# A change to a kernel

A Trainium2 kernel in raw Bass. Each change is traced through the code before it is run; then its result is given, and at the end why.

## The inputs

The reference program's inputs, by name, type and shape:

~~~text
x: float32 [1, 64, 128]
ctx_1024: float32 [1, 6272, 128]
L0_xattn_in_proj_weight: float32 [384, 128]
L0_xattn_in_proj_bias: float32 [384]
L0_xattn_out_proj_weight: float32 [128, 128]
L0_xattn_out_proj_bias: float32 [128]
L0_xattn_lambda_q1: float32 [4]
L0_xattn_lambda_k1: float32 [4]
L0_xattn_lambda_q2: float32 [4]
L0_xattn_lambda_k2: float32 [4]
L0_attn_w_q: float32 [128, 128]
L0_attn_w_k: float32 [128, 128]
L0_attn_w_v: float32 [128, 128]
L0_attn_w_o: float32 [128, 128]
L0_attn_rel_bias_table: float32 [32, 16]
L0_ffn_rw1: float32 [128, 512]
L0_ffn_rb1: float32 [512]
L0_ffn_rw2: float32 [512, 8]
L0_ffn_rb2: float32 [8]
L0_ffn_ew1: float32 [8, 128, 512]
L0_ffn_eb1: float32 [8, 512]
L0_ffn_ew2: float32 [8, 512, 128]
L0_ffn_eb2: float32 [8, 128]
~~~

## The kernel

This version passes the check below. Parts that the changes do not touch are left out, as marked.

~~~python
from contextlib import ExitStack
import numpy as np
import concourse.bass as bass
from concourse import mybir
F32 = mybir.dt.float32
F16 = mybir.dt.float16
U32 = mybir.dt.uint32
ALU = mybir.AluOpType
ACT = mybir.ActivationFunctionType
AX = mybir.AxisListType
P = 128
T = 64
S = 6272
D = 128
H = 16
HD = D // H
SUB = HD // 2
GROUPS = H // 2
GD = 2 * HD
BLK = 32
STK = 4 * GD
VW = HD + 1
KT = S // P
CHUNKS = 7
CK = S // CHUNKS
U = 2 * CHUNKS
UK = S // U
SCALE_IN = 16.0
MSCALE = SCALE_IN * SCALE_IN
MPAIR = float(np.array([MSCALE, MSCALE], np.float16).view(np.float32)[0])
EPS = 1e-5
LAMBDA_INIT = 0.8 - 0.6
E = 8
FH = 512
FC = FH // P
WSCALE = 16.0
N1 = FH + E * FH
N2 = E * FC * D
STAGE = 1024
N_BIAS = 6 * P
HALFROWS = 64
KROWS = 4 * HD
ROW0 = 32
MAX_ROW = (0, 96)
PAIRS = 13
NT = 4
COLS = 2 * T
RING = 3
PROBS = 8
KBUF = 3
CAUGHT_UP = 2
BIAS_AT = 4
SUMS_AT_ROW = (1, 2, 3, 4, 5, 6)
SUMS_AT = (11,)
UNITS_AT = ((1, 1, 1, 1, 1, 1, 2, 1, 1, 2, 1, 1), (1,) * 12, (0,) * 12)
VALUES_AT = ((0, 0, 0, 0, 2, 2, 1, 1, 1, 1, 1, 0), (2, 0, 1, 1, 1, 1, 1, 1, 1, 1, 1, 0), (2, 0, 1, 1, 1, 1, 1, 1, 1, 1, 1, 0))
SPLIT1 = 4 * CK
PER_SLOT = 2 * PAIRS + 1
LAST_E = PER_SLOT * GROUPS - 1
RING_BANK = []
for e in range(LAST_E + 1):
    RING_BANK.append(min((4, 5, 6) if e <= PER_SLOT * (GROUPS - 1) else (4, 5, 6, 2, 3),
                         key=lambda b: max([n for n in range(e) if RING_BANK[n] == b], default=b - 8)))
ORDER = [(x.rstrip("0123456789"), int(x.lstrip("kvmqx") or 0)) for x in (
    "k0 k1 x k2 q0 k3 q1 k4 k5 k6 m0 k7 m1 k8 v0 m2 k9 m3 k10 v1 m4 k11 m5 k12 v2 m6 k13 m7 v3 "
    "m8 v4 m9 v5 m10 v6 m11 v7 m12 v8 m13 v9 m14 m15").split()]
UNITS = [x for x in ORDER if x[0] in "kv"]
FIRST_PASS1 = sum(1 for x in ORDER[:ORDER.index(("m", 1))] if x[0] in "kv")
UNIT_BANK = []
for n in range(len(UNITS)):
    allowed = (4, 5, 6, 7) if UNITS[n][0] == "v" else (4, 5, 6, 2, 3) if n < 5 else (4, 5, 6)
    UNIT_BANK.append(min(allowed, key=lambda b: max([m for m in range(n) if UNIT_BANK[m] == b], default=-1)))
WARM = 8
V_BLOCKS = 10
LATE_V = [(40, 4), (44, 4), (48, 1)]
IDLE = (7, 4, 6, 4, 7, 18, 2, 3)
A_COLS = dict(x=D, ident=P, bk=1, bq=GROUPS, maskq=4, wk=D, wv=D, wq=GROUPS * STK)
A_FIRST = A_COLS["x"] + A_COLS["ident"] + 1 + GROUPS + 4
B_COLS = dict(sel=2 * VW, vb=1, bo=D, lamq=2 * SUB, lamk=2 * SUB, wo=D, awq=D, awk=D, awv=D, awo=2 * D,
              maskk=H // 2, maskh=2, tri=E * E, flip=P, rw2=FC * E, ident2=T)
D_COLS = dict(table=H, onehot=2 * T - 1, spread=E * T, biases=N_BIAS, ones=P, rb2=E)
def offsets(cols):
    out, at = {}, 0
    for k, n in cols.items():
        out[k] = (at, at + n)
        at += n
    return out, at
A_AT, A_N = offsets(A_COLS)
B_AT, B_N = offsets(B_COLS)
D_AT, D_N = offsets(D_COLS)
def perceiver_layer(nc, a_in, ctx_in, b_in, w1_in, w2_in, d_in, bias_scratch, kparts_dram, out):
    with ExitStack() as ctx:
        def sb(name, shape, dt=F32):
            return ctx.enter_context(nc.sbuf_tensor(name, shape, dt))
        def sem(name):
            return ctx.enter_context(nc.semaphore(name))
# ... lines 97 to 149 left out
        x1T = sb("x1T", [P, 2, T])
        qTs = sb("qTs", [P, 2, T])
        kbd = sb("kbd", [P, H // 2, T])
        vbd = sb("vbd", [P, H // 2, BLK])
        relT = sb("relT", [H, 2 * T - 1])
        relb = sb("relb", [P, H // 2, T])
        smx = sb("smx", [P, H // 2])
        ssub = sb("ssub", [P, H // 2, T])
        pT = sb("pT", [P, 4, 2, T])
        ssum = sb("ssum", [P, H // 2])
        rec2 = sb("rec2", [P, H // 2])
# ... lines 161 to 178 left out
        gdiag = sb("gdiag", [T, E, T])
        gall = ssub
        unscale = sb("unscale", [T, P])
        hs = kst[:, 0, 0:4 * 2 * 8 * T].rearrange("p (b m n) -> p b m n", b=4, m=2)
        gated = kbd
        ysum = sb("ysum", [P, 2, T])
        y = sb("y", [T, D])
        def a_(k):
            return wa[:, A_AT[k][0]:A_AT[k][1]]
        def b_(k, n=P):
            return wb[0:n, B_AT[k][0]:B_AT[k][1]]
        def d_(k, n):
            return wd[0:n, D_AT[k][0]:D_AT[k][1]]
        ident = a_("ident")
        p1 = ctx.enter_context(nc.psum_tensor("p1", [P, 2, 2, 512], F32))
        ring = ctx.enter_context(nc.psum_tensor("ring", [P, RING, 512], F32))
        acc = ctx.enter_context(nc.psum_tensor("acc", [P, 512], F32))
# ... lines 196 to 262 left out
        qT_done = sem("self_q_halves_done")
        pT0_done = sem("self_probsT_first_half")
        pT1_done = sem("self_probsT_second_half")
        qk_done = sem("self_qk_done")
        vbd_done = sem("self_v_done")
        sc_ps = sem("self_scores_in_psum")
        smx_done = sem("self_max_done")
        ssub_done = sem("self_shifted")
        sexp_done = sem("self_exp_done")
        pT_ps = sem("self_probsT_in_psum")
        pv_ps = sem("self_values_in_psum")
        ssum_done = sem("self_sums_done")
# ... lines 275 to 290 left out
        hs_done = sem("expert_hidden_done")
        eo_ps = sem("expert_out_in_psum")
        hl_done = sem("expert_hidden_low_done")
        gdiag_done = sem("gates_spread")
        gall_ps = sem("gates_in_psum")
        gall_done = sem("gates_on_all_partitions")
        gated_done = sem("gated_done")
        ysum_done = sem("mixture_summed")
        y_ps = sem("mixture_in_psum")
        y_done = sem("y_done")
        out_done = sem("out_written")
        rel_ps = sem("rel_in_psum")
        rel_sb = sem("rel_in_sbuf")
        rel_out = sem("rel_in_dram")
        rel_in = sem("rel_spread")
        block = ctx.enter_context(nc.Block())
        def entry(g, p, s):
            return PER_SLOT * g + 1 + 2 * p + s + (p == PAIRS - 1 and g < GROUPS - 1)
        def row_entry(g):
            return PER_SLOT * g - 2 if g else 0
        def stacked(g):
            return 32 * (g // KBUF + (g % KBUF == 2))
        def tiles_of(p):
            return range(NT * p, min(NT * p + NT, KT))
        def bank(i):
            return p1[:, i // 2, i % 2, :] if i < 4 else ring[:, i - 4, :] if i < 7 else acc[:, :]
        def rows(s):
            return slice(ROW0 + KROWS * s, ROW0 + KROWS * s + KROWS)
        def tile(s):
            return slice(HALFROWS * s, HALFROWS * s + HALFROWS)
        def by_rows(ap):
            return ap.rearrange("p (c s d a) -> p s d c a", c=2, s=2, a=2)
        po = bank(7)[:, 2 * COLS:2 * COLS + H * VW].rearrange("p (h v) -> p h v", h=H)
        x1_ps = bank(0)[0:T, 0:D]
        x2_ps = bank(4)[0:T, 2 * D:3 * D]
        y_bank = bank(5)[0:T, D:2 * D]
        sc = bank(6).rearrange("p (h k) -> p h k", h=H // 2)
        def q_psum(g0, g1):
            return bank(7 if g0 else 0)[:, T * g0:T * g1].rearrange("p (g t) -> p g t", g=g1 - g0)
        SPLITS = [(p, n, min(n + STAGE, total)) for p, total in enumerate((N1, N2)) for n in range(0, total, STAGE)]
        ALL_READ = LAST_E + 1
        def unit_read(engine, i):
            kind, u = UNITS[i]
            if kind == "v":
                engine.wait_ge(v_read, u + 1)
            elif u % 2 == 0:
                engine.wait_ge(klo_even, u // 2 + 1)
            else:
                engine.wait_ge(k_read, u + 1)
        def bank_read(engine, b, n=len(UNITS)):
            used = [i for i in range(n) if UNIT_BANK[i] == b]
            if used:
                unit_read(engine, used[-1])
        def sums(pe, g):
            pe.wait_ge(acc_saved, g + 1)
            for h in range(2):
                i = 2 * g + h
                last = pe.matmul(po[:, i, :], accs[:, g, COLS * h:COLS * h + COLS],
                                 b_("sel")[:, VW * h:VW * h + VW], start=False, stop=True, skip_group_check=True)
            return last
        def mixture_bias(pe, out, k, n0, n, start=True):
            pe.matmul(out[:, n0:n0 + n], bparts[:, P * k:P * k + P], spread16[:, n0:n0 + n], start=start, stop=False,
                      skip_group_check=True)
        def keep_clock(pe, n):
            for _ in range(n):
                pe.matmul(bank(3)[:, 0:P], warm[:, 0:P], warm[:, 0:P], start=True, stop=True)
        def add_to_bank(pe, out, x):
            pe.matmul(out, ident[0:T, 0:T], x, start=True, stop=False, skip_group_check=True)
        def split_products(pe, out, w, x):
            for wn in range(2):
                for xn_ in range(2):
                    last = pe.matmul(out, w(wn), x(xn_), start=False, stop=True, skip_group_check=True)
            return last
        def tail_pe(pe):
            sums(pe, GROUPS - 1).then_inc(po_ps, 1)
            pe.wait_ge(xbo_done, 1)
            add_to_bank(pe, x1_ps, xbo[:, :])
            keep_clock(pe, IDLE[0])
            pe.wait_ge(attn_done, 1)
            pe.matmul(bank(5)[:, 0:T], o2[:, :, :].rearrange("p h v -> p (h v)"), b_("ident2"), start=True,
                      stop=True).then_inc(attnT_ps, 1)
            keep_clock(pe, IDLE[1])
            pe.wait_ge(attnT_done, 1)
            pe.matmul(x1_ps, attnT[:, :], b_("wo"), start=False, stop=True, skip_group_check=True).then_inc(proj1_ps, 1)
            pe.wait_ge(ring_read, ALL_READ)
            pe.wait_ge(rel_in, 32)
            pe.matmul(bank(6), b_("flip"), relb[:, :, :].rearrange("p h k -> p (h k)"), start=True, stop=False,
                      skip_group_check=True)
            keep_clock(pe, IDLE[2])
            pe.wait_ge(xn_done, 2)
            pe.transpose(bank(5)[:, 0:T], xn[:, :], ident[0:T, 0:T]).then_inc(xnT_ps, 1)
            keep_clock(pe, IDLE[3])
            pe.wait_ge(xnT_done, 2)
            pe.matmul(bank(4)[:, 0:T], b_("awq"), x1T[:, 0, :], start=True, stop=True)
            pe.matmul(bank(2)[:, 0:T], b_("awk"), x1T[:, 0, :], start=True, stop=True).then_inc(qk_ps, 1)
            pe.wait_ge(x1_done, 1)
            pe.matmul(bank(7)[:, 0:D], x1T[:, :, :].rearrange("p a t -> p (a t)"), b_("awv"),
                      start=True, stop=True).then_inc(v_ps, 1)
            keep_clock(pe, IDLE[4])
            pe.wait_ge(qk_done, 1)
            pe.wait_ge(qT_done, 2)
            pe.matmul(bank(6), qTs[:, :, :].rearrange("p a t -> p (a t)"), kbd[:, :, :].rearrange("p h k -> p (h k)"),
                      start=False, stop=True, skip_group_check=True).then_inc(sc_ps, 1)
            add_to_bank(pe, x2_ps, x1[:, :])
            keep_clock(pe, IDLE[5])
            for n in range(4):
                if n % 2 == 0:
                    pe.wait_ge(sexp_done, n // 2 + 1)
                if n == 2:
                    pe.wait_ge(vbd_done, 2)
                last = pe.transpose(bank(5 + 2 * (n // 2))[:, P * (n % 2):P * (n % 2) + P],
                                    sexp[:, 2 * n:2 * n + 2, :].rearrange("p h k -> p (h k)"), ident)
                if n % 2 == 1:
                    last.then_inc(pT_ps, 1)
            keep_clock(pe, IDLE[6])
            for m in range(4):
                if m % 2 == 0:
                    pe.wait_ge((pT0_done, pT1_done)[m // 2], 1)
                for half in range(2):
                    last = pe.matmul(bank(4)[BLK * m:BLK * m + BLK, T * half:T * half + T], vbd[:, 4 * half + m, :],
                                     pT[:, m, half, :], start=(m >= 2 and half == 0), stop=True,
                                     skip_group_check=True)
            last.then_inc(pv_ps, 1)
            pe.wait_ge(rspread_done, 1)
            pe.transpose(bank(2)[:, 0:2 * T], rspread[:, :, :, :].rearrange("p m h v -> p (m h v)"),
                         ident).then_inc(recT_ps, 1)
            keep_clock(pe, IDLE[7])
            pe.wait_ge(attn2_done, 1)
            for half in range(2):
                last = pe.matmul(x2_ps, attn2[:, half, :], b_("awo")[:, D * half:D * half + D], start=False,
                                 stop=(half == 1), skip_group_check=True)
            last.then_inc(proj2_ps, 1)
            pe.wait_ge(biases_split, 1)
            mixture_bias(pe, bank(6), 4, 0, FC * T)
            for b in range(4):
                mixture_bias(pe, bank(b), b, 0, 8 * T)
            mixture_bias(pe, bank(7), 5, 0, E // 2 * T)
            mixture_bias(pe, bank(6), 5, E // 2 * T, E // 2 * T, start=False)
            pe.wait_ge(xn_done, 3)
            pe.transpose(bank(4)[:, 0:T], xn[:, :], ident[0:T, 0:T]).then_inc(xnT_ps, 1)
# ... lines 431 to 438 left out
            def expert_hidden(b):
                for n in range(8):
                    k = FH + (8 * b + n) * P
                    last = split_products(pe, bank(b)[:, T * n:T * n + T],
                                          lambda m: w1p[:, m, k:k + P], lambda m: x2T[:, m, :])
                last.then_inc(he_ps, 1)
            def expert_out(b):
                pe.wait_ge(hl_done, b + 1)
                for n in range(8):
                    e, f = 2 * b + n // FC, n % FC
                    k = (e * FC + f) * D
                    last = split_products(pe, bank(7 if e < E // 2 else 6)[:, T * e:T * e + T],
                                          lambda m: w2p[:, m, k:k + D], lambda m: hs[:, b, m, T * n:T * n + T])
                return last
            expert_hidden(0)
            pe.wait_ge(hr_done, 1)
            pe.matmul(bank(5)[0:T, 0:E], d_("ones", 1)[:, 0:T], d_("rb2", 1), start=False, stop=False,
                      skip_group_check=True)
            for f in range(FC):
                last = pe.matmul(bank(5)[0:T, 0:E], hr[:, f, :], b_("rw2")[:, E * f:E * f + E],
                                 start=False, stop=(f == FC - 1), skip_group_check=True)
            last.then_inc(lg_ps, 1)
            for b in range(1, 4):
                expert_hidden(b)
            expert_out(0)
            expert_out(1).then_inc(eo_ps, 1)
            pe.wait_ge(gdiag_done, 1)
            pe.wait_ge(unscale_set, 1)
            pe.matmul(bank(4), unscale[:, :], gdiag[:, :, :].rearrange("p e t -> p (e t)"), start=True,
                      stop=True).then_inc(gall_ps, 1)
            expert_out(2)
            expert_out(3).then_inc(eo_ps, 1)
            for half in range(2):
                pe.wait_ge(ysum_done, half + 1)
                last = pe.matmul(y_bank, ysum[:, half, :], ident, start=False, stop=(half == 1), skip_group_check=True)
            last.then_inc(y_ps, 1)
        def tail_act(act):
            act.wait_ge(ln_s, 4 + 1)
            nc.scalar.copy(x1[:, :], x1_ps).then_inc(x1_done, 1)
            act.wait_ge(qk_ps, 1)
            for half in range(2):
                nc.scalar.activation(qTs[:, half, :], bank(4)[:, 0:T], ACT.Copy,
                                     scale=b_("maskh")[:, half:half + 1]).then_inc(qT_done, 1)
            act.wait_ge(vbd_zero, 1)
            act.wait_ge(v_ps, 1)
            for h2 in range(2):
                r = T * h2
                nc.scalar.copy(vbd[r:r + T, :, HD * h2:HD * h2 + HD],
                               bank(7)[r:r + T, 0:D].rearrange("p (n h v) -> p n h v", h=2, v=HD)[:, :, h2, :]
                               ).then_inc(vbd_done, 1)
            for n in range(2):
                act.wait_ge(ssub_done, n + 1)
                nc.scalar.activation(sexp[:, 4 * n:4 * n + 4, :], ssub[:, 4 * n:4 * n + 4, :],
                                     ACT.Exp).then_inc(sexp_done, 1)
            act.wait_ge(pT_ps, 2)
            nc.scalar.copy(pT[:, 2:4, :, :].rearrange("p a b t -> p (a b t)"),
                           bank(7)[:, 0:2 * P]).then_inc(pT1_done, 1)
            act.wait_ge(recT_ps, 1)
            nc.scalar.copy(recT[:, :, :].rearrange("p a t -> p (a t)"), bank(2)[:, 0:2 * T]).then_inc(recT_done, 1)
            act.wait_ge(ln_s, 8 + 1)
            nc.scalar.copy(x2[:, :], x2_ps).then_inc(x2_done, 1)
            act.wait_ge(hr_ps, 1)
            nc.scalar.activation(hr[:, :, :].rearrange("p f t -> p (f t)"), bank(6)[:, 0:FC * T], ACT.Relu,
                                 scale=1.0 / WSCALE).then_inc(hr_done, 1)
            for b in range(4):
                act.wait_ge(he_ps, b + 1)
                nc.scalar.activation(hs[:, b, 0, :], bank(b), ACT.Relu).then_inc(hs_done, 1)
                if b == 1:
                    act.wait_ge(gate_s, 3)
                    nc.scalar.activation(lexp[:, :], lsub[:, :], ACT.Exp).then_inc(lexp_done, 1)
            act.wait_ge(gall_ps, 1)
            nc.scalar.copy(gall[:, :, :].rearrange("p e t -> p (e t)"), bank(4)).then_inc(gall_done, 1)
        def deviation(pool, n):
            pool.wait_ge(ln_s, 4 * n + 3)
            nc.gpsimd.tensor_tensor(rstd[:, :], veps[:, :], power[:, :], ALU.pow).then_inc(ln_s, 1)
        def layer_norm(dve, x_ps, x, x_done, n):
            nc.vector.bn_stats(stats[:, :], x_ps).then_inc(ln_s, 1)
            dve.wait_ge(ln_s, 4 * n + 1)
            nc.vector.bn_aggr(mv[:, :], stats[:, :]).then_inc(ln_s, 1)
            dve.wait_ge(ln_s, 4 * n + 2)
            nc.vector.tensor_scalar(veps[:, :], mv[:, 1:2], EPS, None, ALU.add).then_inc(ln_s, 1)
            dve.wait_ge(x_done, 1)
            dve.wait_ge(ln_s, 4 * n + 4)
            nc.vector.tensor_scalar(xn[:, :], x, mv[:, 0:1], rstd[:, 0:1],
                                    ALU.subtract, ALU.mult).then_inc(xn_done, 1)
        def tail_dve(dve):
            dve.wait_ge(po_ps, 1)
            nc.vector.reciprocal(rec[:, :], po[:, :, HD]).then_inc(norm_s, 1)
            dve.wait_ge(norm_s, 1)
            dve.wait_ge(coef_done, 2)
            nc.vector.scalar_tensor_tensor(out=o2[:, :, :], in0=po[:, :, 0:HD], scalar=coef[:, 0:1],
                                           in1=rec[:, :].unsqueeze(2).to_broadcast([P, H, HD]),
                                           op0=ALU.mult, op1=ALU.mult).then_inc(attn_done, 1)
            dve.wait_ge(attnT_ps, 1)
            nc.vector.tensor_scalar(attnT[:, :], bank(5)[:, 0:T], vbt[:, 0:1], None, ALU.add).then_inc(attnT_done, 1)
            dve.wait_ge(proj1_ps, 1)
            layer_norm(dve, x1_ps, x1[:, :], x1_done, 1)
            dve.wait_ge(xnT_ps, 2)
            nc.vector.tensor_copy(x1T[:, :, :],
                                  bank(5)[:, 0:T].unsqueeze(1).to_broadcast([P, 2, T])).then_inc(xnT_done, 1)
            dve.wait_ge(qk_ps, 1)
            nc.vector.tensor_tensor(kbd[:, :, :], bank(2)[:, 0:T].unsqueeze(1).to_broadcast([P, H // 2, T]),
                                    b_("maskk").unsqueeze(2).to_broadcast([P, H // 2, T]), ALU.mult).then_inc(qk_done, 1)
            dve.wait_ge(sc_ps, 1)
            nc.vector.tensor_reduce(smx[:, :], sc, AX.X, ALU.max).then_inc(smx_done, 1)
            dve.wait_ge(smx_done, 1)
            for n in range(2):
                heads = slice(4 * n, 4 * n + 4)
                nc.vector.tensor_tensor(ssub[:, heads, :], sc[:, heads, :],
                                        smx[:, heads].unsqueeze(2).to_broadcast([P, 4, T]),
                                        ALU.subtract).then_inc(ssub_done, 1)
            for n in range(2):
                dve.wait_ge(sexp_done, n + 1)
                nc.vector.tensor_reduce(ssum[:, 4 * n:4 * n + 4], sexp[:, 4 * n:4 * n + 4, :], AX.X,
                                        ALU.add).then_inc(ssum_done, 1)
                if n == 0:
                    dve.wait_ge(pT_ps, 1)
                    nc.vector.tensor_copy(pT[:, 0:2, :, :].rearrange("p a b t -> p (a b t)"),
                                          bank(5)[:, 0:2 * P]).then_inc(pT0_done, 1)
            dve.wait_ge(ssum_done, 2)
            nc.vector.reciprocal(rec2[:, :], ssum[:, :]).then_inc(rec2_done, 1)
            dve.wait_ge(rec2_done, 1)
            dve.wait_ge(rspread_zero, 1)
            nc.vector.tensor_copy(rspread[:, :, 0:2, :], rec2[:, :].rearrange("p (m h) -> p m h", h=2)
                                  .unsqueeze(3).to_broadcast([P, 4, 2, HD])).then_inc(rspread_done, 1)
            dve.wait_ge(pv_ps, 1)
            dve.wait_ge(recT_done, 1)
            nc.vector.tensor_tensor(attn2[:, :, :].rearrange("p a t -> p (a t)"), bank(4)[:, 0:2 * T],
                                    recT[:, :, :].rearrange("p a t -> p (a t)"), ALU.mult).then_inc(attn2_done, 1)
            dve.wait_ge(proj2_ps, 1)
            layer_norm(dve, x2_ps, x2[:, :], x2_done, 2)
            dve.wait_ge(xnT_ps, 3)
            nc.vector.tensor_copy(x2T[:, 0, :], bank(4)[:, 0:T]).then_inc(xnT_done, 1)
            dve.wait_ge(xnT_done, 3)
            nc.vector.tensor_tensor(x2T[:, 1, :], bank(4)[:, 0:T], x2T[:, 0, :], ALU.subtract).then_inc(xnT_done, 1)
            def low_hidden(b):
                dve.wait_ge(hs_done, b + 1)
                nc.vector.scalar_tensor_tensor(out=hs[:, b, 1, :], in0=bank(b), scalar=0.0, in1=hs[:, b, 0, :],
                                               op0=ALU.max, op1=ALU.subtract).then_inc(hl_done, 1)
            dve.wait_ge(lg_ps, 1)
            nc.vector.tensor_copy(lg[:, :], bank(5)[0:T, 0:E]).then_inc(gate_s, 1)
            dve.wait_ge(gate_s, 1)
            nc.vector.tensor_reduce(lmx[:, :], lg[:, :], AX.X, ALU.max).then_inc(gate_s, 1)
            dve.wait_ge(gate_s, 2)
            nc.vector.tensor_scalar(lsub[:, :], lg[:, :], lmx[:, 0:1], None, ALU.subtract).then_inc(gate_s, 1)
            other = lg[:, :].unsqueeze(1).to_broadcast([T, E, E])
            own = lg[:, :].unsqueeze(2).to_broadcast([T, E, E])
            nc.vector.tensor_tensor(gt[:, :, :], other, own, ALU.is_gt).then_inc(gate_s, 1)
            nc.vector.tensor_tensor(eq[:, :, :], other, own, ALU.is_equal).then_inc(gate_s, 1)
            dve.wait_ge(gate_s, 5)
            nc.vector.tensor_tensor(eqt[:, :, :].rearrange("p a b -> p (a b)"), eq[:, :, :].rearrange("p a b -> p (a b)"),
                                    b_("tri", T), ALU.mult).then_inc(gate_s, 1)
            dve.wait_ge(gate_s, 6)
            nc.vector.tensor_tensor(ahead[:, :, :], gt[:, :, :], eqt[:, :, :], ALU.add).then_inc(gate_s, 1)
            dve.wait_ge(gate_s, 7)
            nc.vector.tensor_reduce(rank[:, :], ahead[:, :, :], AX.X, ALU.add).then_inc(gate_s, 1)
            low_hidden(0)
            dve.wait_ge(gate_s, 8)
            dve.wait_ge(lexp_done, 1)
            nc.vector.scalar_tensor_tensor(out=sel2[:, :], in0=rank[:, :], scalar=2.0, in1=lexp[:, :],
                                           op0=ALU.is_lt, op1=ALU.mult).then_inc(gate_s, 1)
            dve.wait_ge(gate_s, 9)
            nc.vector.tensor_reduce(den[:, :], sel2[:, :], AX.X, ALU.add).then_inc(gate_s, 1)
            dve.wait_ge(gate_s, 10)
            nc.vector.reciprocal(rden[:, :], den[:, :]).then_inc(gate_s, 1)
            low_hidden(1)
            dve.wait_ge(gate_s, 11)
            nc.vector.scalar_tensor_tensor(
                out=gdiag[:, :, :], in0=sel2[:, :].unsqueeze(2).to_broadcast([T, E, T]), scalar=rden[:, 0:1],
                in1=ident[0:T, 0:T].unsqueeze(1).to_broadcast([T, E, T]), op0=ALU.mult, op1=ALU.mult
            ).then_inc(gdiag_done, 1)
            for b in range(2, 4):
                low_hidden(b)
            dve.wait_ge(gall_done, 1)
            for n in range(2):
                half = slice(E // 2 * n, E // 2 * n + E // 2)
                dve.wait_ge(eo_ps, n + 1)
                nc.vector.tensor_tensor(gated[:, half, :].rearrange("p e t -> p (e t)"),
                                        bank(7 - n)[:, E // 2 * T * n:E // 2 * T * (n + 1)],
                                        gall[:, half, :].rearrange("p e t -> p (e t)"), ALU.mult).then_inc(gated_done, 1)
                dve.wait_ge(gated_done, n + 1)
                nc.vector.tensor_reduce(ysum[:, n, :], gated[:, half, :].rearrange("p e t -> p t e"), AX.X,
                                        ALU.add).then_inc(ysum_done, 1)
            dve.wait_ge(y_ps, 1)
            nc.vector.tensor_copy(y[:, :], y_bank).then_inc(y_done, 1)
        def load_context(engine, c):
            engine.dma_start(ctxT[:, CK * c:CK * c + CK], ctx_in[:, CK * c:CK * c + CK]).then_inc(ctx_in_s[c], 16)
        @block.sync
        def _(sp):
            def stack_part(g, a, k0, k1, keys, done):
                dst = kst[ROW0 + a:ROW0 + 2 * KROWS:2, g % KBUF, k0:k1]
                src = keys[GD * g:GD * g + GD, a, k0:k1].unsqueeze(1).to_broadcast([GD, 2, k1 - k0])
                sp.dma_start(dst, src).then_inc(done, 16)
            def spread_keys(n):
                k0, k1 = SPLIT1 * n, (SPLIT1, S)[n]
                sp.dma_start(kparts_dram[:, :, k0:k1], kparts[:, :, k0:k1]).then_inc(k_out[n], 16)
            A_WV, A_WQ = A_AT["wv"][0], A_AT["wq"][0]
# ... lines 636 to 669 left out
            for half in range(2):
                src = bass.AP(bias_scratch.tensor, bias_scratch.offset + half * (H // 2) * n,
                              [[1, T], [n, H // 2], [1, T]])
                sp.dma_start(relb[T * half:T * half + T, :, :], src).then_inc(rel_in, 16)
            sp.wait_ge(y_done, 1)
            sp.dma_start(out, y[:, :]).then_inc(out_done, 16)
            sp.wait_ge(out_done, 16)
        @block.gpsimd
        def _(pool):
# ... lines 679 to 687 left out
            for u in range(1, U, 2):
                n = u // 2
                k = slice(UK * u, UK * u + UK)
                pool.wait_ge(k_read, u + 1)
                nc.gpsimd.tensor_copy(kparts[:, 0, k], kf[:, n % 2, :]).then_inc(khi_odd, 1)
# ... lines 693 to 696 left out
            nc.gpsimd.tensor_tensor(
                qraw[:, 1:GROUPS, :].rearrange("p g (a t) -> p g a t", a=2),
                qpart[:, 1:GROUPS, :].unsqueeze(2).to_broadcast([P, GROUPS - 1, 2, T]),
                msub[:, :].unsqueeze(1).unsqueeze(3).to_broadcast([P, GROUPS - 1, 2, T]),
                ALU.mult).then_inc(q_done, 1)
            nc.gpsimd.memset(kst[:, 2, :].bitcast(F32), MPAIR).then_inc(kst_set[2], 1)
            nc.gpsimd.memset(vall[:, :, :, :].rearrange("p t g (h v) -> p (t g h) v", v=VW)[:, :, HD:VW],
# ... lines 704 to 714 left out
            def load(n):
                p, k0, k1 = SPLITS[n]
                pool.dma_start(stage[:, n % 2, 0:k1 - k0], (w1_in, w2_in)[p][:, k0:k1]).then_inc(w_in[n % 2], 16)
            load(0)
            load(1)
            for n, (p, k0, k1) in enumerate(SPLITS):
                part = (w1p, w2p)[p]
                w = stage[:, n % 2, 0:k1 - k0]
                pool.wait_ge(w_in[n % 2], 16 * (n // 2 + 1))
                nc.gpsimd.tensor_scalar(w, w, WSCALE, None, ALU.mult).then_inc(w_scaled, 1)
                pool.wait_ge(w_scaled, n + 1)
                nc.gpsimd.tensor_copy(part[:, 0, k0:k1], w).then_inc(w_high, 1)
# ... lines 727 to 731 left out
            nb = N_BIAS - D
            both, low = slice(0, 2 * BLK), slice(BLK, 2 * BLK)
            pool.wait_ge(d_in_s, 16)
            pool.wait_ge(w_split, len(SPLITS))
            nc.gpsimd.memset(bparts[:, :].bitcast(U32), 0).then_inc(bias_s, 1)
            nc.gpsimd.memset(spread16[:, :].bitcast(U32), 0).then_inc(bias_s, 1)
            nc.gpsimd.tensor_scalar(bscaled[:, 0:nb], d_("biases", 2 * BLK)[:, 0:nb], WSCALE, None,
                                    ALU.mult).then_inc(bias_s, 1)
            nc.gpsimd.tensor_scalar(bscaled[:, nb:N_BIAS], d_("biases", 2 * BLK)[:, nb:N_BIAS], WSCALE ** 2, None,
                                    ALU.mult).then_inc(bias_s, 1)
            pool.wait_ge(bias_s, 4)
            nc.gpsimd.tensor_copy(spread16[both, :], d_("spread", 2 * BLK)).then_inc(bias_s, 1)
# ... lines 744 to 750 left out
        @block.scalar
        def _(act):
            for c in range(2):
                load_context(act, c)
            act.wait_ge(table_in, 1)
            nc.scalar.activation(spare[:, :], spare[:, :], ACT.Exp)
            def save_values(t0, nt, src):
                dst = vall[:, t0:t0 + nt, :, :].rearrange("p t g (h v) -> p t (g h) v", v=VW)[:, :, :, 0:HD]
                nc.scalar.copy(dst, src.rearrange("p (t h v) -> p t h v", t=nt, v=HD)).then_inc(v_read, 1)
            act.wait_ge(wk_done, 2)
            for kind, u in ORDER:
                if kind in "kv":
                    i = UNITS.index((kind, u))
                    act.wait_ge(unit_full, i + 1)
                if kind == "k" and u % 2 == 0:
                    nc.scalar.activation(kparts[:, 0, UK * u:UK * u + UK], bank(UNIT_BANK[i])[:, 0:UK],
                                         ACT.Identity, bias=bk16[:, :]).then_inc(k_read, 1)
                elif kind == "k":
                    if u >= 4:
                        act.wait_ge(klo_odd, u // 2 - 1)
                    nc.scalar.activation(kf[:, u // 2 % 2, :], bank(UNIT_BANK[i])[:, 0:UK],
                                         ACT.Identity, bias=bk16[:, :]).then_inc(k_read, 1)
                elif kind == "v":
                    save_values(NT * u, NT, bank(UNIT_BANK[i]))
                elif (kind, u) == ("q", 1):
                    act.wait_ge(q_ps, 2)
                    act.wait_ge(qmask, 3)
                    nc.scalar.activation(qlow[:, 1:GROUPS, :], q_psum(1, GROUPS), ACT.Copy,
                                         scale=mlow16[:, 0:1]).then_inc(q_low, 1)
            def max_row(g):
                act.wait_ge(ring_full, row_entry(g) + 1)
                nc.scalar.copy(qmax[:, g % 2, :], bank(RING_BANK[row_entry(g)])[:, 0:COLS]).then_inc(ring_read, 1)
            def exponents(g, p):
                q = PAIRS * g + p
                n = len(tiles_of(p))
                for s in range(2):
                    e = entry(g, p, s)
                    act.wait_ge(ring_full, e + 1)
                    nc.scalar.activation(probs[:, q % PROBS, s, 0:n, :],
                                         bank(RING_BANK[e])[:, 0:n * COLS].rearrange("p (i n) -> p i n", n=COLS),
                                         ACT.Exp, scale=SUB ** -0.5 / MSCALE).then_inc(ring_read, 1)
            def save_sums(g):
                act.wait_ge(probs_free, PAIRS * (g + 1))
                nc.scalar.copy(accs[:, g, :], acc[:, 0:2 * COLS]
                               ).then_inc(acc_saved, 1)
            max_row(0)
            for g in range(GROUPS):
                for p in range(PAIRS):
# ... lines 799 to 801 left out
                    if g == 0 and p < len(LATE_V):
                        t0, nt = LATE_V[p]
                        act.wait_ge(unit_full, len(UNITS) + p + 1)
                        save_values(t0, nt, bank(7)[:, 0:nt * D])
                    if g > 0 and p == 0:
                        save_sums(g - 1)
                    if g == GROUPS - 1 and p == 5:
                        act.wait_ge(lam_s, 2)
                        nc.scalar.activation(lame[:, :], lamd[:, :], ACT.Exp).then_inc(lam_e, 1)
            save_sums(GROUPS - 1)
            tail_act(act)
        @block.vector
        def _(dve):
# ... lines 815 to 818 left out
            nc.vector.bn_stats(stats[:, :], a_("x")[0:T, :]).then_inc(ln_s, 1)
            nc.vector.tensor_scalar(bk16[:, :], a_("bk"), SCALE_IN, None, ALU.mult).then_inc(wk_done, 1)
            dve.wait_ge(ln_s, 1)
            nc.vector.bn_aggr(mv[:, :], stats[:, :]).then_inc(ln_s, 1)
            dve.wait_ge(ln_s, 2)
            nc.vector.tensor_scalar(veps[:, :], mv[:, 1:2], EPS, None, ALU.add).then_inc(ln_s, 1)
            nc.vector.tensor_copy(pick[:, :].rearrange("p (s d c a) -> p s d c a", s=2, c=2, a=2),
                                  by_rows(ident[:, 0:STK])).then_inc(pick_done, 1)
            nc.vector.tensor_scalar(wk16[:, :], a_("wk"), SCALE_IN, None, ALU.mult).then_inc(wk_done, 1)
            by_sub = ident[:, ROW0:ROW0 + 2 * KROWS].rearrange("p (s a r) -> p a s r", s=2, a=2)
            nc.vector.tensor_reduce(msub[:, :], by_sub, AX.XY, ALU.add).then_inc(qmask, 1)
            nc.vector.tensor_reduce(mlow[:, :], ident.rearrange("p (n c) -> p n c", c=4)[:, :, 2:4], AX.XY,
                                    ALU.add).then_inc(qmask, 1)
            dve.wait_ge(qmask, 2)
            nc.vector.tensor_scalar(mlow16[:, :], mlow[:, :], SCALE_IN, None, ALU.mult).then_inc(qmask, 1)
            dve.wait_ge(ln_s, 4)
            nc.vector.tensor_scalar(xn[:, :], a_("x")[0:T, :], mv[:, 0:1], rstd[:, 0:1],
                                    ALU.subtract, ALU.mult).then_inc(xn_done, 1)
            def split_queries(g0, g1, done):
                nc.vector.scalar_tensor_tensor(out=qpart[:, g0:g1, :], in0=q_psum(g0, g1), scalar=SCALE_IN,
                                               in1=qlow[:, g0:g1, :], op0=ALU.mult, op1=ALU.subtract).then_inc(done, 1)
            def chunk_max(n):
                g, u = n // U, n % U
                dve.wait_ge(p1_full, n + 1)
                nc.vector.tensor_reduce(mx[:, g % 2, :, u], p1[:, n % 2, :, 0:UK], AX.X, ALU.max).then_inc(p1_empty, 1)
                if u == U - 1:
                    dve.wait_ge(p1_empty, n + 1)
                    if g > 1:
                        dve.wait_ge(ring_read, row_entry(g - 2) + 1)
                    nc.vector.tensor_reduce(negmax[:, g % 2, MAX_ROW[0]:MAX_ROW[1] + 1:MAX_ROW[1] - MAX_ROW[0]],
                                            mx[:, g % 2, :, :], AX.X, ALU.max, negate=True).then_inc(m_ready, 1)
            dve.wait_ge(nm_zero, 1)
            for kind, u in ORDER:
# ... lines 852 to 863 left out
                elif (kind, u) == ("q", 0):
                    dve.wait_ge(q_ps, 1)
                    dve.wait_ge(qmask, 3)
                    nc.vector.tensor_scalar(qlow[:, 0:1, :], q_psum(0, 1), mlow16[:, 0:1], None,
                                            ALU.mult).then_inc(q0_s, 1)
                    dve.wait_ge(q0_s, 1)
                    split_queries(0, 1, q0_s)
                    dve.wait_ge(q0_s, 2)
                    nc.vector.tensor_tensor(qraw[:, 0, :].rearrange("p (a t) -> p a t", a=2),
                                            qpart[:, 0, :].unsqueeze(1).to_broadcast([P, 2, T]),
                                            msub[:, :].unsqueeze(2).to_broadcast([P, 2, T]),
                                            ALU.mult).then_inc(q0_done, 1)
                elif (kind, u) == ("q", 1):
                    dve.wait_ge(q_low, 1)
                    split_queries(1, GROUPS, q_part)
                    nc.vector.tensor_copy(ident16[:, :], ident).then_inc(id16_done, 1)
                    nc.vector.tensor_scalar(ident_m[:, :], ident, 1.0 / MSCALE, None, ALU.mult).then_inc(idm_done, 1)
                elif kind == "m":
                    chunk_max(u)
            for n in range(1 + max(u for k, u in ORDER if k == "m"), U * GROUPS):
                chunk_max(n)
            dve.wait_ge(b_in_s, 16)
            nc.vector.tensor_tensor(lamp[:, :, :].rearrange("p a b -> p (a b)"), b_("lamq"), b_("lamk"),
                                    ALU.mult).then_inc(lam_s, 1)
            dve.wait_ge(lam_s, 1)
            nc.vector.tensor_reduce(lamd[:, :], lamp[:, :, :], AX.X, ALU.add).then_inc(lam_s, 1)
            nc.vector.memset(coef[0:T, :], 1.0 - LAMBDA_INIT).then_inc(coef_done, 1)
            nc.vector.tensor_tensor(xbo[:, :], a_("x")[0:T, :], b_("bo", T), ALU.add).then_inc(xbo_done, 1)
            dve.wait_ge(rel_ps, 1)
            nc.vector.tensor_copy(relT[:, :], bank(1)[0:H, 0:2 * T - 1]).then_inc(rel_sb, 1)
# ... lines 894 to 896 left out
            nc.vector.tensor_scalar(coef2[:, :], lamx[:, :], -LAMBDA_INIT, 1.0 - LAMBDA_INIT,
                                    ALU.add, ALU.mult).then_inc(lam_s, 1)
            dve.wait_ge(lam_s, 4)
            nc.vector.tensor_copy(coef[T:P, :], coef2[T:P, :]).then_inc(coef_done, 1)
            nc.vector.scalar_tensor_tensor(out=vbt[:, :], in0=coef2[:, :], scalar=1.0 - LAMBDA_INIT, in1=b_("vb"),
                                           op0=ALU.add, op1=ALU.mult).then_inc(vbt_done, 1)
            tail_dve(dve)
        @block.tensor
        def _(pe):
            def project_keys(u):
                i = UNITS.index(("k", u))
                bank_read(pe, UNIT_BANK[i], i)
                pe.wait_ge(ctx_in_s[u // 2], 16)
                pe.matmul(bank(UNIT_BANK[i])[:, 0:UK], wk16[:, :], ctxT[:, UK * u:UK * u + UK],
                          start=True, stop=True).then_inc(unit_full, 1)
            def project_values(t0, nt, dst):
                if t0 == 0:
                    pe.wait_ge(wv_in, 16)
                for t in range(nt):
                    k = P * (t0 + t)
                    last = pe.matmul(dst[:, P * t:P * t + P], ctxT[:, k:k + P], a_("wv"), start=True, stop=True)
                last.then_inc(unit_full, 1)
            def project_queries(g0, g1):
                for g in range(g0, g1):
                    for s in range(2):
                        c = STK * g + KROWS * s
                        last = pe.matmul(q_psum(g0, g1)[rows(s), g - g0, :], wqp[:, c:c + KROWS], xnT[:, :], start=False, stop=True,
                                         skip_group_check=True)
                last.then_inc(q_ps, 1)
# ... lines 926 to 946 left out
            def max_row(g):
# ... lines 948 to 957 left out
                pe.matmul(dst, negmax[:, g % 2, :], ident_m[:, :], start=False, stop=True,
                          skip_group_check=True).then_inc(ring_full, 1)
            def entry_free(e):
                used = [n for n in range(e) if RING_BANK[n] == RING_BANK[e]]
                if used:
                    pe.wait_ge(ring_read, used[-1] + 1)
                elif RING_BANK[e] < 4:
                    pe.wait_ge(p1_empty, U * GROUPS)
                else:
                    bank_read(pe, RING_BANK[e])
            def logits(g, p, s, i):
                t = NT * p + i
                return pe.matmul(bank(RING_BANK[entry(g, p, s)])[:, COLS * i:COLS * i + COLS],
                                 kst[tile(s), g % KBUF, P * t:P * t + P], qmax[tile(s), g % 2, :],
                                 start=True, stop=True)
# ... lines 973 to 1030 left out
            def units(n):
                nonlocal issued
                for _ in range(min(n, U * GROUPS - issued)):
                    pass1(issued)
                    issued += 1
            def next_values(n):
                for _ in range(n):
                    values(*waiting.pop(0))
# ... lines 1039 to 1090 left out
def _buckets():
    half, exact, far = 16, 8, 128
    out = []
    for d in range(1 - T, T):
        n = abs(d)
        large = exact + int(np.float32(np.log(np.float32(max(n, 1)) / np.float32(exact)))
                            / np.float32(np.log(far / exact)) * np.float32(half - exact))
        out.append((half if d > 0 else 0) + (n if n < exact else min(large, half - 1)))
    return out
def _pack(cols, total, rows, parts):
    a = np.zeros((rows, total), np.float32)
    for k, v in parts.items():
        a[0:v.shape[0], cols[k][0]:cols[k][1]] = v
    return a
def kernel(**inputs):
# ... lines 1106 to 1108 left out
    L = "L0_"
# ... lines 1110 to 1117 left out
    maskk = (r[:, None] // HD % (H // 2) == np.arange(H // 2)[None, :])
# ... lines 1119 to 1131 left out
    b = _pack(B_AT, B_N, P, dict(
        sel=sel, vb=inb[2 * D:, None], ident2=np.tile(np.eye(T), (2, 1)),
# ... lines 1134 to 1139 left out
        flip=np.kron(np.eye(2), np.eye(T)[::-1])))
# ... lines 1141 to 1155 left out
    args = [nc.dram_tensor(k, v.shape, F32, kind="ExternalInput").ap() for k, v in arrays.items()]
    scratch = nc.dram_tensor("relative_bias", (H, 2 * T - 1), F32, kind="Internal").ap()
    kparts = nc.dram_tensor("key_parts", (D, 2, S), F16, kind="Internal").ap()
    out = nc.dram_tensor("out_dram", (T, D), F32, kind="ExternalOutput").ap()
# ... lines 1160 to 1163 left out
~~~

## The check

Each version is built for the chip and then run in the instruction-level simulator with its race detector on. The run must end, and the outputs must be finite and agree with the reference within bounds. A version can fail by a data race, a semaphore race, a deadlock, NaN or inf, wrong values, a read of memory that it has not written, or a refusal by the build. The simulator fills memory that was never written with NaN and refuses most reads of bytes that still belong to an earlier tile.

## Change 1, to the kernel above

~~~diff
--- before.py
+++ after.py
@@ -324,7 +324,10 @@
         x1_ps = bank(0)[0:T, 0:D]
         x2_ps = bank(4)[0:T, 2 * D:3 * D]
         y_bank = bank(5)[0:T, D:2 * D]
-        sc = bank(6).rearrange("p (h k) -> p h k", h=H // 2)
+        def scores(n):
+            return bank((6, 1)[n])[:, 0:4 * T]
+        def by_head(n):
+            return scores(n).rearrange("p (h k) -> p h k", h=4)
         def q_psum(g0, g1):
             return bank(7 if g0 else 0)[:, T * g0:T * g1].rearrange("p (g t) -> p g t", g=g1 - g0)
         SPLITS = [(p, n, min(n + STAGE, total)) for p, total in enumerate((N1, N2)) for n in range(0, total, STAGE)]
@@ -374,8 +377,9 @@
             pe.matmul(x1_ps, attnT[:, :], b_("wo"), start=False, stop=True, skip_group_check=True).then_inc(proj1_ps, 1)
             pe.wait_ge(ring_read, ALL_READ)
             pe.wait_ge(rel_in, 32)
-            pe.matmul(bank(6), b_("flip"), relb[:, :, :].rearrange("p h k -> p (h k)"), start=True, stop=False,
-                      skip_group_check=True)
+            for n in range(2):
+                pe.matmul(scores(n), b_("flip"), relb[:, 4 * n:4 * n + 4, :].rearrange("p h k -> p (h k)"), start=True,
+                          stop=False, skip_group_check=True)
             keep_clock(pe, IDLE[2])
             pe.wait_ge(xn_done, 2)
             pe.transpose(bank(5)[:, 0:T], xn[:, :], ident[0:T, 0:T]).then_inc(xnT_ps, 1)
@@ -387,10 +391,12 @@
             pe.matmul(bank(7)[:, 0:D], x1T[:, :, :].rearrange("p a t -> p (a t)"), b_("awv"),
                       start=True, stop=True).then_inc(v_ps, 1)
             keep_clock(pe, IDLE[4])
-            pe.wait_ge(qk_done, 1)
             pe.wait_ge(qT_done, 2)
-            pe.matmul(bank(6), qTs[:, :, :].rearrange("p a t -> p (a t)"), kbd[:, :, :].rearrange("p h k -> p (h k)"),
-                      start=False, stop=True, skip_group_check=True).then_inc(sc_ps, 1)
+            for n in range(2):
+                pe.wait_ge(qk_done, n + 1)
+                pe.matmul(scores(n), qTs[:, :, :].rearrange("p a t -> p (a t)"),
+                          kbd[:, 4 * n:4 * n + 4, :].rearrange("p h k -> p (h k)"),
+                          start=False, stop=True, skip_group_check=True).then_inc(sc_ps, 1)
             add_to_bank(pe, x2_ps, x1[:, :])
             keep_clock(pe, IDLE[5])
             for n in range(4):
@@ -490,6 +496,9 @@
                 act.wait_ge(ssub_done, n + 1)
                 nc.scalar.activation(sexp[:, 4 * n:4 * n + 4, :], ssub[:, 4 * n:4 * n + 4, :],
                                      ACT.Exp).then_inc(sexp_done, 1)
+            act.wait_ge(pT_ps, 1)
+            nc.scalar.copy(pT[:, 0:2, :, :].rearrange("p a b t -> p (a b t)"),
+                           bank(5)[:, 0:2 * P]).then_inc(pT0_done, 1)
             act.wait_ge(pT_ps, 2)
             nc.scalar.copy(pT[:, 2:4, :, :].rearrange("p a b t -> p (a b t)"),
                            bank(7)[:, 0:2 * P]).then_inc(pT1_done, 1)
@@ -537,24 +546,23 @@
             nc.vector.tensor_copy(x1T[:, :, :],
                                   bank(5)[:, 0:T].unsqueeze(1).to_broadcast([P, 2, T])).then_inc(xnT_done, 1)
             dve.wait_ge(qk_ps, 1)
-            nc.vector.tensor_tensor(kbd[:, :, :], bank(2)[:, 0:T].unsqueeze(1).to_broadcast([P, H // 2, T]),
-                                    b_("maskk").unsqueeze(2).to_broadcast([P, H // 2, T]), ALU.mult).then_inc(qk_done, 1)
-            dve.wait_ge(sc_ps, 1)
-            nc.vector.tensor_reduce(smx[:, :], sc, AX.X, ALU.max).then_inc(smx_done, 1)
-            dve.wait_ge(smx_done, 1)
             for n in range(2):
                 heads = slice(4 * n, 4 * n + 4)
-                nc.vector.tensor_tensor(ssub[:, heads, :], sc[:, heads, :],
+                nc.vector.tensor_tensor(kbd[:, heads, :], bank(2)[:, 0:T].unsqueeze(1).to_broadcast([P, 4, T]),
+                                        b_("maskk")[:, heads].unsqueeze(2).to_broadcast([P, 4, T]),
+                                        ALU.mult).then_inc(qk_done, 1)
+            for n in range(2):
+                heads = slice(4 * n, 4 * n + 4)
+                dve.wait_ge(sc_ps, n + 1)
+                nc.vector.tensor_reduce(smx[:, heads], by_head(n), AX.X, ALU.max).then_inc(smx_done, 1)
+                dve.wait_ge(smx_done, n + 1)
+                nc.vector.tensor_tensor(ssub[:, heads, :], by_head(n),
                                         smx[:, heads].unsqueeze(2).to_broadcast([P, 4, T]),
                                         ALU.subtract).then_inc(ssub_done, 1)
             for n in range(2):
                 dve.wait_ge(sexp_done, n + 1)
                 nc.vector.tensor_reduce(ssum[:, 4 * n:4 * n + 4], sexp[:, 4 * n:4 * n + 4, :], AX.X,
                                         ALU.add).then_inc(ssum_done, 1)
-                if n == 0:
-                    dve.wait_ge(pT_ps, 1)
-                    nc.vector.tensor_copy(pT[:, 0:2, :, :].rearrange("p a b t -> p (a b t)"),
-                                          bank(5)[:, 0:2 * P]).then_inc(pT0_done, 1)
             dve.wait_ge(ssum_done, 2)
             nc.vector.reciprocal(rec2[:, :], ssum[:, :]).then_inc(rec2_done, 1)
             dve.wait_ge(rec2_done, 1)
~~~

### Trace

1. The diff, hunk by hunk.
 - `sc`, a 512-column view of bank 6, becomes `scores(n)`, columns 0:256 of bank 6 or bank 1, and `by_head(n)`, its [P, 4, 64] view.
 - The flip matmul becomes two, over `relb` heads 0:4 and 4:8.
 - The score matmul becomes two, each waiting `qk_done` n+1 and incrementing `sc_ps`; the `qT_done` wait moves first.
 - ACT gains `pT_ps` >= 1 and the copy of bank 5 to `pT[:, 0:2]` with `pT0_done`.
 - DVE builds `kbd` in two halves, reduces and subtracts per half, and loses the bank 5 copy with its `pT_ps` wait.

2. Shapes. `bank(1)` is `p1[:, 0, 1, :]`, 512 fp32 columns. `[:, 0:4 * T]` is 256 columns, and `h=4` leaves k=64. `relb[:, 4 * n:4 * n + 4, :]` flattens to 256 contiguous columns, as does the `kbd` slice. Outputs are [128, 256] and stay in one bank. `smx[:, heads]` is [P, 4], matching the reduction. No printed line uses the old name `sc`; the left-out stretch of `tail_pe` does not show whether it does, and scores have no evident place there.

3. Does bank 1 still hold something when flip n=1 writes it? Its last printed earlier use is `nc.vector.tensor_copy(relT[:, :], bank(1)[0:H, 0:2 * T - 1]).then_inc(rel_sb, 1)`. PE first waits `rel_in` >= 32, two DMAs of 16 each loading `relb` from `bias_scratch`, which is filled from `relT`. The `rel_sb` wait of that store lies in left-out sync lines, but `relb` data itself depends on it. The pass 1 maxima in bank 1 were read by `chunk_max`, earlier on DVE than the relT copy, and that copy waits for `rel_ps`, whose matmul already overwrote bank 1. PE's wait before that matmul is unprinted and unchanged. Flip n=1 adds no earlier access than it.

4. What about bank 1 as a logits bank? `RING_BANK` admits 4, 5, 6 and, for the last entries, 2 and 3. `UNIT_BANK` admits 4 to 7, 2 and 3. Neither list includes 1. `keep_clock` uses bank 3. Bank 1 is therefore idle from the rel matmul onward. Bank 6 remains covered by `pe.wait_ge(ring_read, ALL_READ)`.

5. Written bits. Flip n=0 has start=True into bank 6, flip n=1 start=True into bank 1. The Trainium skill's PSUM page says first_mm clears the whole 2 KiB bank in the written quadrants. All 128 output partitions are written, so each flip clears its own bank and sets bits for columns 0:256. Between flips and scores PE writes banks 3, 5, 4, 2, 7: `transpose(bank(5)...)`, `bank(4)`, `bank(2)`, `bank(7)`. No start touches 6 or 1. Score n with start=False then adds to the flipped bias. Had both halves shared one bank, the second start would have cleared the first's bits; here they do not.

6. `kbd` halves. DVE n=0 writes heads 0:4, `qk_done` = 1; n=1 writes heads 4:8, `qk_done` = 2. PE score n=0 waits 1 and reads heads 0:4; n=1 waits 2 and reads heads 4:8. All other printed increments of `qk_done` are gone. While score n=0 writes bank 6, DVE may read bank 2: different banks. Each product has one PSUM input (bank 2) and one SBUF input, `maskk` with columns 0:4 or 4:8 of its 8. Legal for VectorE.

7. Moved `qT_done` wait. ACT gives two increments after `qk_ps` = 1, needing nothing from `qk_done`. So the exchange forms no cycle. `add_to_bank(pe, x2_ps, x1[:, :])` starts in bank 4 after PE has seen `qT_done` 2, so the ACT reads of bank 4 are finished; `x1_done` was waited before the value matmul.

8. DVE maxima. n=0: `sc_ps` >= 1, reduce bank 6, `smx_done` = 1, waited, subtract bank 6, `ssub_done` = 1. PE may be writing bank 1 meanwhile, a different bank from 6. n=1: `sc_ps` >= 2, reduce bank 1, `smx_done` = 2, waited, subtract, `ssub_done` = 2. Each increment has one ordered source on DVE or PE. The same-engine reads of `smx` have their semaphore waits. Numerically, each head keeps its own maximum over 64 keys, as before.

9. Does moving the copy to ACT deadlock? ACT runs exp n=0 (`sexp_done` 1), exp n=1 (`sexp_done` 2), then waits `pT_ps` 1. PE transposes n=0, 1 after `sexp_done` 1 and increments `pT_ps`; for n=2 it waits `sexp_done` 2 and `vbd_done` 2, both already issued by ACT before. `pT_ps` reaches 2 without any pT wait. PE then waits `pT0_done` and later `pT1_done`, both from ACT. ACT waits `recT_ps` only after. DVE waits `sexp_done` 1 and 2, then `rec2_done` and `rspread_zero`; none needs the removed copy.

10. Bank 5 handover. The prior reader, the x1T copy, was acknowledged by `xnT_done` 2. ACT copies columns 0:256 of bank 5 while PE writes bank 7 or bank 3. No DVE instruction reads bank 5 then. The next printed PE use, the router group, comes after PE waited `pT0_done`. The destination `pT[:, 0:2, :, :]` is 256 fp32 columns, disjoint from `pT[:, 2:4]`; the values matmuls for m=0, 1 wait `pT0_done`.

11. Removed DVE wait `pT_ps` >= 1. What leaned on it? After it DVE writes `rec2`, `rspread`, `attn2`. `attn2` waits `pv_ps`, which follows all pT reads. `rspread` waits `rspread_zero`. Nothing else needed it.

12. Later reuse. `mixture_bias` rewrites banks 6 and 1 with start=True after PE has seen `sexp_done` 2, which follows ACT's `ssub_done` 2 wait and thus both DVE reads of bank 1. `gated = kbd` is overwritten by DVE after `sc_ps` 2, when PE has read both halves. `gall = ssub` is written by ACT after `gall_ps`, a matmul waiting on `gdiag_done`, long after both exps. Bank 2's second DVE read precedes `qk_done` 2, which PE awaited before the recT transpose.

13. Weighing. No certain or schedule-dependent fault appeared. The riskiest new access is flip n=1 into bank 1 after the relative-bias use; `pe.wait_ge(rel_in, 32)` closes it through the data chain from `rel_sb`, with the middle link unprinted. The reuse by `mixture_bias` is closed by `pe.wait_ge(sexp_done, n // 2 + 1)`. The forecast is a pass.

Verdict before the run: it passes the check (chance of passing: 92 in 100).

### Result

The version passed the check. It also gave the right result on a Trainium2 chip.

## Why change 1 passed

A near version failed with a data race:

~~~text
PsumBankConflict: PSUM bank conflict (core 0): DVE READ(ring) and the earlier PE WRITE(ring) both use PSUM bank 6, partitions 0-31, and nothing orders them: the earlier instruction is PE instruction #1589 and engine DVE is only synchronized with PE instructions through #1588.
Prior Instruction I-3386 :  PE Matmult wait:S[self_qk_done]>=2 out=[dt.float32@ring_set+1280:[[1536, 128], [1, 256]]] in=[dt.float32@kbd_set+256:[[512, 128], [1, 256]], dt.float32@qTs_set:[[128, 128], [1, 128]]] start_tensor_calc=False stop_tensor_calc=True tile_size=(128, 128) tile_position=(0, 0)  update:S[self_scores_in_psum]++1
[cut]
~~~

From that version to this one:

~~~diff
--- before.py
+++ after.py
@@ -325,5 +325,8 @@
         x2_ps = bank(4)[0:T, 2 * D:3 * D]
         y_bank = bank(5)[0:T, D:2 * D]
-        sc = bank(6).rearrange("p (h k) -> p h k", h=H // 2)
+        def scores(n):
+            return bank((6, 1)[n])[:, 0:4 * T]
+        def by_head(n):
+            return scores(n).rearrange("p (h k) -> p h k", h=4)
         def q_psum(g0, g1):
             return bank(7 if g0 else 0)[:, T * g0:T * g1].rearrange("p (g t) -> p g t", g=g1 - g0)
@@ -375,6 +378,7 @@
             pe.wait_ge(ring_read, ALL_READ)
             pe.wait_ge(rel_in, 32)
-            pe.matmul(bank(6), b_("flip"), relb[:, :, :].rearrange("p h k -> p (h k)"), start=True, stop=False,
-                      skip_group_check=True)
+            for n in range(2):
+                pe.matmul(scores(n), b_("flip"), relb[:, 4 * n:4 * n + 4, :].rearrange("p h k -> p (h k)"), start=True,
+                          stop=False, skip_group_check=True)
             keep_clock(pe, IDLE[2])
             pe.wait_ge(xn_done, 2)
@@ -391,5 +395,5 @@
             for n in range(2):
                 pe.wait_ge(qk_done, n + 1)
-                pe.matmul(bank(6)[:, 4 * T * n:4 * T * n + 4 * T], qTs[:, :, :].rearrange("p a t -> p (a t)"),
+                pe.matmul(scores(n), qTs[:, :, :].rearrange("p a t -> p (a t)"),
                           kbd[:, 4 * n:4 * n + 4, :].rearrange("p h k -> p (h k)"),
                           start=False, stop=True, skip_group_check=True).then_inc(sc_ps, 1)
@@ -551,7 +555,7 @@
                 heads = slice(4 * n, 4 * n + 4)
                 dve.wait_ge(sc_ps, n + 1)
-                nc.vector.tensor_reduce(smx[:, heads], sc[:, heads, :], AX.X, ALU.max).then_inc(smx_done, 1)
+                nc.vector.tensor_reduce(smx[:, heads], by_head(n), AX.X, ALU.max).then_inc(smx_done, 1)
                 dve.wait_ge(smx_done, n + 1)
-                nc.vector.tensor_tensor(ssub[:, heads, :], sc[:, heads, :],
+                nc.vector.tensor_tensor(ssub[:, heads, :], by_head(n),
                                         smx[:, heads].unsqueeze(2).to_broadcast([P, 4, T]),
                                         ALU.subtract).then_inc(ssub_done, 1)
~~~

The halves are pipelined: DVE waits `sc_ps` >= 1 and reads scores 0 while PE, released by `qk_done` >= 2, may be writing scores 1. What keeps this legal is `bank((6, 1)[n])[:, 0:4 * T]`, which gives each half its own PSUM bank.

The near version had the same two matmuls and staged waits, but put the second result at `bank(6)[:, 4 * T * n:4 * T * n + 4 * T]`. The message shows that write at `ring_set+1280` (1024 + 256, the upper half of bank 6), waiting `self_qk_done` >= 2, as PE #1589. DVE was synchronized only through #1588. The columns did not overlap, but the bank did. The PSUM page of the Trainium skill states the deciding rule, and the message applies it: two engines must be ordered per bank and 32-partition quadrant, not per address.

Separate banks also require the flip to be split: each `start=True` clears bits in its own bank, and each `start=False` score adds to its own bias. Bank 1's earlier reader, the `relT` copy, feeds `relb` through DMAs ending in `pe.wait_ge(rel_in, 32)`; the middle of that chain is unprinted. The later `mixture_bias` write comes after PE has seen `sexp_done` 2, which follows both DVE subtractions.

The trace in hindsight. The forecast was right. Step 8 decided it: DVE reads bank 6 while PE may write bank 1, exactly the overlap the near version had inside bank 6. Step 5 correctly closed the written bits.

Step 4 is false in "Bank 1 is therefore idle from the rel matmul onward": the `relT` copy reads bank 1 after that matmul, and `mixture_bias` and `expert_hidden(1)` write it later. Steps 3 and 12 cover the copy and the bias write.

Step 3 rested on the left-out `rel_sb` wait, and step 2 on unseen lines of `tail_pe`. The simulator pass settles both doubts for the checker. The separate chip run gave the right result.

To carry over. When a PSUM result is split so that one engine reads the first part while TensorE writes the second, check that the parts lie in different banks or different 32-partition quadrants, not merely different columns. Also check that each bank gets its own starting matmul and that its earlier readers are finished.
